# A change to a kernel

A Trainium2 kernel in Tile for eight cores. Each change is traced through the code before it is run; then its result is given, and at the end why.

## The inputs

From the reference program:

~~~python
kernel_name = 'mk_prb_d1_jaxref_r8_9a3f7e'
_drawn_inputs = setup_float32
def setup_float32(seed: int=0):
    np.random.seed(seed)
    _w = jnp.asarray
    def _L0_attn_setup():
        import jax, jax.numpy as jnp
        import numpy as np
        B, S, E, H = (4, 256, 128, 16)
        D = E // H
        def _split_heads(x):
            b, s, _ = x.shape
            return x.reshape(b, s, H, D).transpose(0, 2, 1, 3)
        key = jax.random.key(0)
        ks = jax.random.split(key, 6)
        scale = 1.0 / np.sqrt(E)
        return {'inputs': jax.random.normal(ks[0], (B, S, E), dtype=jnp.float32), 'Wq': jax.random.normal(ks[1], (E, E), dtype=jnp.float32) * scale, 'bq': jnp.zeros((E,), dtype=jnp.float32), 'Wk': jax.random.normal(ks[2], (E, E), dtype=jnp.float32) * scale, 'bk': jnp.zeros((E,), dtype=jnp.float32), 'Wv': jax.random.normal(ks[3], (E, E), dtype=jnp.float32) * scale, 'bv': jnp.zeros((E,), dtype=jnp.float32), 'Wo': jax.random.normal(ks[4], (E, E), dtype=jnp.float32) * scale, 'bo': jnp.zeros((E,), dtype=jnp.float32)}
    _L0_attn_in = _L0_attn_setup()
    def _L0_ffn_setup():
        import jax, jax.numpy as jnp
        import numpy as np
        TOP_K = 2
        key = jax.random.key(0)
        k0, k1, k2, k3, k4 = jax.random.split(key, 5)
        B, S, D, H, E = (4, 256, 128, 256, 8)
        x = jax.random.normal(k0, (B, S, D), dtype=jnp.float32)
        router_w = jax.random.normal(k1, (E, D), dtype=jnp.float32) * D ** (-0.5)
        w_gate = jax.random.normal(k2, (E, D, H), dtype=jnp.float32) * D ** (-0.5)
        w_up = jax.random.normal(k3, (E, D, H), dtype=jnp.float32) * D ** (-0.5)
        w_down = jax.random.normal(k4, (E, H, D), dtype=jnp.float32) * H ** (-0.5)
        return {'x': x, 'router_w': router_w, 'w_gate': w_gate, 'w_up': w_up, 'w_down': w_down}
    _L0_ffn_in = _L0_ffn_setup()
    _d = {'L0_attn_inputs': _L0_attn_in['inputs'], 'L0_attn_Wq': _L0_attn_in['Wq'], 'L0_attn_bq': _L0_attn_in['bq'], 'L0_attn_Wk': _L0_attn_in['Wk'], 'L0_attn_bk': _L0_attn_in['bk'], 'L0_attn_Wv': _L0_attn_in['Wv'], 'L0_attn_bv': _L0_attn_in['bv'], 'L0_attn_Wo': _L0_attn_in['Wo'], 'L0_attn_bo': _L0_attn_in['bo'], 'L0_ffn_router_w': _L0_ffn_in['router_w'], 'L0_ffn_w_gate': _L0_ffn_in['w_gate'], 'L0_ffn_w_up': _L0_ffn_in['w_up'], 'L0_ffn_w_down': _L0_ffn_in['w_down']}
    _x0 = _d['L0_attn_inputs']
    _d['L0_attn_inputs'] = jax.random.normal(jax.random.fold_in(jax.random.key(0), 1), (4, 1024, 128), dtype=_x0.dtype)
    del _x0
    return _d
def setup_float32(seed=0):
    import zlib
    import numpy as np
    out = dict(_drawn_inputs(seed))
    spreads = {'L0_attn_bq': (0.0, 0.8),
     'L0_attn_bk': (0.0, 0.8),
     'L0_attn_bv': (0.0, 0.1),
     'L0_attn_bo': (0.0, 0.1)}
    factors = {}
    for name, (base, spread) in spreads.items():
        noise = np.random.default_rng([zlib.crc32(name.encode()), seed]).standard_normal(out[name].shape)
        drawn = base * np.exp(spread * noise) if base else spread * noise
        out[name] = jnp.asarray(drawn.astype(out[name].dtype))
    for name, factor in factors.items():
        out[name] = (out[name] * factor).astype(out[name].dtype)
    return out
def setup_inputs():
    return {k: jnp.asarray(v).astype(jnp.bfloat16) for k, v in setup_float32(0).items()}
~~~

## The kernel

This version passes the check below.

~~~python
from itertools import zip_longest
import concourse.bass as bass
from concourse import mybir
from concourse.libnrt import (
    PhysicalAddress,
    get_dma_mask_from_physical,
    logical_to_physical_core_id,
)
F32 = mybir.dt.float32
BF16 = mybir.dt.bfloat16
I32 = mybir.dt.int32
ALU = mybir.AluOpType
ACT = mybir.ActivationFunctionType
AX = mybir.AxisListType
SAFE_SCORE = 70.0
def input_shard_spec():
    return {"L0_attn_inputs": (("core_a", "core_b"), "hbm", None)}
def _constants(nc, cp):
    ident = cp.tile([128, 128], BF16, name="ident")
    nc.gpsimd.memset(ident[:], 1.0)
    nc.gpsimd.affine_select(
        out=ident[:], in_=ident[:], compare_op=ALU.is_equal, fill=0.0,
        base=0, pattern=[[-1, 128]], channel_multiplier=1,
    )
    scr = cp.tile([128, 2], F32, name="scr")
    nc.gpsimd.memset(scr[:], 1e-5)
    vext = cp.tile([128, 8, 16, 9], BF16, name="vext")
    nc.gpsimd.memset(vext[:, :, :, 8:9], 1.0)
    recv = cp.tile([128, 8, 512], BF16, name="recv")
    nc.gpsimd.memset(recv[:, 1:8].bitcast(F32), 0.0)
    xnTo = cp.tile([128, 512], BF16, name="xnTo")
    return ident, scr, vext, recv, xnTo
def kernel(tc, ins, outs):
    nc = tc.nc
    out = outs[0]
    x_in = ins["L0_attn_inputs"]
    Wq, Wk, Wv, Wo = (ins["L0_attn_" + n] for n in ("Wq", "Wk", "Wv", "Wo"))
    bq, bk, bv, bo = (ins["L0_attn_" + n] for n in ("bq", "bk", "bv", "bo"))
    rw, wg, wu, wd = (ins["L0_ffn_" + n] for n in ("router_w", "w_gate", "w_up", "w_down"))
    PE, DVE, POOL, SP, ACTE = (
        mybir.EngineType.PE,
        mybir.EngineType.DVE,
        mybir.EngineType.Pool,
        mybir.EngineType.SP,
        mybir.EngineType.Activation,
    )
    INV = 1.0 / (8.0**0.5)
    with (
        tc.sbuf_pool(name="const", bufs=1) as cp,
        tc.sbuf_pool(name="pp", bufs=4) as ppool,
        tc.sbuf_pool(name="hp", bufs=3) as hpool,
        tc.psum_pool(name="ps", bufs=1) as ps,
        tc.psum_pool(name="pw", bufs=1) as pw,
        tc.psum_pool(name="po", bufs=1) as po,
        tc.manual_schedule(),
        tc.collective(
            replica_groups=[list(range(8))],
            shared_outs=[(consts := _constants(nc, cp))[3][:], consts[4][:]], sems=4,
        ) as cc,
    ):
        ident, scr, vext, recv, xnTo = consts
        xs = cp.tile([128, 4, 128], BF16, name="xs")
        x_rows = x_in[0].rearrange("(p j) d -> p j d", j=4)
        nc.sync.dma_start(out=xs[:, 0:2], in_=x_rows[:, 0:2])
        nc.sync.dma_start(out=xs[:, 2:4], in_=x_rows[:, 2:4])
        wqk = cp.tile([128, 2, 128], BF16, name="wqk")
        wg_sb = cp.tile([128, 8, 256], BF16, name="wg_sb")
        nc.sync.dma_start(out=wg_sb[:, 0:4], in_=wg[0:4].rearrange("e d h -> d e h"))
        nc.sync.dma_start(out=wqk[:, 1], in_=Wk[:, :])
        nc.sync.dma_start(out=wqk[:, 0], in_=Wq[:, :])
        bqk = cp.tile([128, 2], BF16, name="bqk")
        nc.sync.dma_start(out=bqk[:, 0:1], in_=bq[:].unsqueeze(1))
        nc.sync.dma_start(out=bqk[:, 1:2], in_=bk[:].unsqueeze(1))
        rw_sb = cp.tile([8, 128], BF16, name="rw_sb")
        nc.sync.dma_start(out=rw_sb[:], in_=rw[:, :])
        nc.sync.dma_start(out=wg_sb[:, 4:8], in_=wg[4:8].rearrange("e d h -> d e h"))
        wvo = cp.tile([128, 2, 128], BF16, name="wvo")
        nc.sync.dma_start(out=wvo[:, 0], in_=Wv[:, :])
        bvo_bc = cp.tile([128, 2, 128], BF16, name="bvo_bc")
        nc.sync.dma_start(out=bvo_bc[:, 0], in_=bv[:].unsqueeze(0).to_broadcast([128, 128]))
        wu_sb = cp.tile([128, 8, 256], BF16, name="wu_sb")
        nc.sync.dma_start(out=bvo_bc[:, 1], in_=bo[:].unsqueeze(0).to_broadcast([128, 128]))
        wd_sb = cp.tile([128, 8, 2, 128], BF16, name="wd_sb")
        ones = cp.tile([128, 512], BF16, name="ones")
        nc.vector.memset(ones[:], 1.0)
        bcol = cp.tile([128, 2], F32, name="bcol")
        nc.scalar.activation(scr[:, 0:1], scr[:, 1:2], ACT.Sqrt)
        idv = ident[:].rearrange("p (g s d) -> p s g d", g=4, s=4)
        km = cp.tile([128, 4], F32, name="km")
        nc.vector.tensor_reduce(out=km[:], in_=idv, axis=AX.XY, op=ALU.add)
        kone = cp.tile([128, 5], F32, name="kone")
        nc.vector.tensor_reduce(out=kone[:, 0:4], in_=idv[:, :, :, 0], axis=AX.X, op=ALU.add)
        nc.vector.tensor_copy(out=kone[:, 4:5], in_=kone[:, 0:1])
        qm = cp.tile([128, 4], F32, name="qm")
        nc.vector.tensor_scalar(
            out=qm[:], in0=kone[:, 1:5], scalar1=-1.0, scalar2=1.0, op0=ALU.mult, op1=ALU.add
        )
        blk = cp.tile([128, 16], F32, name="blk")
        nc.vector.tensor_reduce(
            out=blk[:], in_=ident[:].rearrange("p (h d) -> p h d", d=8), axis=AX.X, op=ALU.add
        )
        warm = ps.tile([128, 2, 512], F32, name="warm", offset=8192)
        for i in range(54):
            nc.tensor.matmul(warm[:, i % 2, 0:64], lhsT=ones[:, 0:128], rhs=ones[:, 0:64], start=True, stop=True)
        stats = cp.tile([128, 4, 6], F32, name="stats")
        mv = cp.tile([128, 4, 2], F32, name="mv")
        rstd = cp.tile([128, 4], F32, name="rstd")
        std = cp.tile([128, 4], F32, name="std")
        xn = cp.tile([128, 4, 128], BF16, name="xn")
        xnTm = cp.tile([128, 512], BF16, name="xnTm")
        xnT = (xnTm, xnTo)
        def ln_stats(a, b):
            for j in range(a, b):
                nc.vector.bn_stats(out=stats[:, j], in_=xs[:, j])
            for j in range(a, b):
                nc.vector.bn_aggr(out=mv[:, j], in_=stats[:, j])
            nc.scalar.activation(std[:, a:b], mv[:, a:b, 1], ACT.Sqrt, bias=scr[:, 1:2])
        def ln_apply(j):
            nc.vector.tensor_scalar(
                out=xn[:, j], in0=xs[:, j], scalar1=mv[:, j, 0:1], scalar2=rstd[:, j : j + 1],
                op0=ALU.subtract, op1=ALU.mult,
            )
        qc = cp.tile([128, 512], BF16, name="qc")
        kc = cp.tile([128, 2, 512], BF16, name="kc")
        qT = cp.tile([128, 4, 512], BF16, name="qT")
        kT = cp.tile([128, 4, 2, 512], BF16, name="kT")
        tg = cp.tile([128, 16, 512], F32, name="tg")
        def xtrans(js, pool, tag):
            tp = pool.tile([128, len(js), 128], BF16, name="tp", tag=tag)
            for i, j in enumerate(js):
                nc.tensor.transpose(tp[:, i], xn[:, j], ident[:])
            return tp
        def proj(i, h, pool, tag):
            w = pool.tile([128, 512], F32, name="w", tag=tag)
            nc.tensor.matmul(w[:], lhsT=wqk[:, i], rhs=xnT[h][:], start=True, stop=True)
            return w
        def wgate(c):
            return wg_sb[:, c // 2, (c % 2) * 128 : (c % 2 + 1) * 128]
        def gate_tanh(c0, nc_, t0, nt, r):
            gp = ps.tile([128, nc_, nt], F32, name="gp", offset=4096 * r)
            for c in range(c0, c0 + nc_):
                nc.tensor.matmul(
                    gp[:, c - c0], lhsT=wgate(c), rhs=xnTm[:, t0 : t0 + nt], start=True, stop=True,
                )
            nc.scalar.activation(tg[:, c0 : c0 + nc_, t0 : t0 + nt], gp[:], ACT.Tanh, scale=0.5)
        def kset(s, h):
            nc.gpsimd.tensor_scalar(
                out=kT[:, s, h], in0=kc[:, h], scalar1=km[:, s : s + 1], scalar2=kone[:, s + 1 : s + 2],
                op0=ALU.mult, op1=ALU.add,
            )
        def qset(s):
            nc.gpsimd.tensor_scalar(
                out=qT[:, s], in0=qc[:], scalar1=qm[:, s : s + 1], scalar2=0.0, op0=ALU.mult, op1=ALU.add
            )
        def bias(dst, w, i, a):
            nc.vector.tensor_scalar(
                out=dst, in0=w[:], scalar1=bcol[:, i : i + 1], scalar2=0.0, op0=ALU.add, op1=ALU.max,
                accum_out=am[:, 0, a : a + 1],
            )
        def lowest(src, a):
            nc.vector.tensor_scalar(
                out=junk[:], in0=src, scalar1=-1.0, scalar2=0.0, op0=ALU.mult, op1=ALU.max,
                accum_out=am[:, 1, a : a + 1],
            )
        def arms():
            for arm in tc.SwitchCoreId([POOL], n=128):
                base = arm.logical - arm.logical % 8
                yield arm, arm.logical % 8, [
                    logical_to_physical_core_id(base + k, arm.node_id_4) % 128 for k in range(8)
                ]
        def swap():
            for arm, r, phys in arms():
                to = PhysicalAddress.from_phys(phys[r ^ 1], node_id=arm.node_id_4)
                cc.remote_dma(
                    xnTo[:], xnTm[:], remote_sem=cc.sems[3], pid=to.pnc, routing_id=to.rid,
                    dma_engine_mask=get_dma_mask_from_physical(phys[r], phys[r ^ 1]),
                )
                cc.wait_entry_barrier(synchronizes=[recv[:], xnTo[:]])
                cc.wait_inc(
                    cc.sems[3], get_dma_mask_from_physical(phys[r ^ 1], phys[r]).bit_count(), acquire=[xnTo[:]]
                )
        def flat(t):
            return t[:].rearrange("p j t -> p (j t)")
        xmT = cp.tile([128, 4, 128], BF16, name="xmT")
        rwT = cp.tile([128, 8], BF16, name="rwT")
        lgc = cp.tile([128, 5, 8], F32, name="lgc")
        lg = cp.tile([128, 4, 8], F32, name="lg")
        mw = cp.tile([128, 4, 8], F32, name="mw")
        mx8 = cp.tile([128, 4, 8], F32, name="mx8")
        rep = cp.tile([128, 4, 8], F32, name="rep")
        sel = cp.tile([128, 4, 8], F32, name="sel")
        th = cp.tile([128, 4, 8], F32, name="th")
        gs = cp.tile([128, 4], F32, name="gs")
        gate = cp.tile([128, 4, 8], BF16, name="gate")
        am = cp.tile([128, 3, 3], F32, name="am")
        junk = cp.tile([128, 512], BF16, name="junk")
        pr = cp.tile([128, 1], F32, name="pr")
        bmax = cp.tile([1, 1], F32, name="bmax")
        okf = cp.tile([1, 1], I32, name="okf")
        def match(j):
            nc.vector.match_replace(out=rep[:, j], in_to_replace=mx8[:, j], in_values=lg[:, j], imm_value=-3.0e38)
        ln_stats(0, 2)
        ln_stats(2, 4)
        nc.gpsimd.tensor_copy(out=bcol[:], in_=bqk[:])
        nc.scalar.activation(scr[:, 0:1], scr[:, 1:2], ACT.Exp)
        nc.vector.reciprocal(rstd[:, 0:2], std[:, 0:2])
        ln_apply(0)
        ln_apply(1)
        nc.vector.reciprocal(rstd[:, 2:4], std[:, 2:4])
        tr = ps.tile([128, 5, 128], BF16, name="tr", offset=0)
        for j in range(4):
            nc.tensor.transpose(tr[:, j], xs[:, j], ident[:])
        ta = xtrans((0, 1), pw, "w")
        ln_apply(2)
        nc.vector.tensor_copy(out=xnTm[:, 0:256], in_=flat(ta))
        ln_apply(3)
        gate_tanh(0, 4, 0, 256, 1)
        tb = xtrans((2, 3), po, "o")
        gate_tanh(4, 4, 0, 256, 2)
        nc.tensor.transpose(tr[:, 4, 0:8], rw_sb[:], ident[0:8, 0:8])
        nc.vector.tensor_copy(out=xnTm[:, 256:512], in_=flat(tb))
        nc.vector.tensor_copy(out=xmT[:], in_=tr[:, 0:4])
        nc.vector.tensor_copy(out=rwT[:], in_=tr[:, 4, 0:8])
        swap()
        ko = proj(1, 0, po, "o")
        cq = proj(0, 0, pw, "w")
        gate_tanh(0, 4, 256, 256, 0)
        bias(kc[:, 0], ko, 1, 1)
        bias(qc[:], cq, 0, 0)
        gate_tanh(4, 4, 256, 256, 1)
        nc.scalar.dma_start(out=wu_sb[:], in_=wu[:].rearrange("e d h -> d e h"))
        gate_tanh(8, 2, 0, 512, 2)
        ko = proj(1, 1, po, "o")
        gate_tanh(10, 2, 0, 512, 0)
        nc.scalar.dma_start(out=wd_sb[:], in_=wd[:].rearrange("e (c p) d -> p e c d", p=128))
        w = pw.tile([128, 5, 8], F32, name="w", tag="w")
        for j in range(4):
            nc.tensor.matmul(w[:, j], lhsT=xmT[:, j], rhs=rwT[:], start=True, stop=True)
        nc.tensor.matmul(w[:, 4], lhsT=ones[:, 0:128], rhs=rwT[:], start=True, stop=True)
        bias(kc[:, 1], ko, 1, 2)
        lowest(kc[:, 0], 1)
        lowest(qc[:], 0)
        lowest(kc[:, 1], 2)
        nc.vector.tensor_tensor(out=am[:, 2], in0=am[:, 0], in1=am[:, 1], op=ALU.max)
        nc.vector.scalar_tensor_tensor(
            out=pr[:], in0=am[:, 2, 1:2], scalar=am[:, 2, 2:3], in1=am[:, 2, 0:1], op0=ALU.max, op1=ALU.mult
        )
        nc.scalar.dma_start(out=wvo[:, 1], in_=Wo[:, :])
        gate_tanh(12, 2, 0, 512, 1)
        gate_tanh(14, 2, 0, 512, 2)
        kset(0, 0)
        qset(0)
        kset(0, 1)
        kset(1, 0)
        qset(1)
        kset(1, 1)
        for s in range(2, 4):
            kset(s, 0)
            qset(s)
            kset(s, 1)
        def churn(at, n):
            nc.tensor.matmul(
                at[:, 0:n], lhsT=ones[:, 0:128], rhs=ones[:, 0:n], start=True, stop=True, skip_group_check=True
            )
        def vproj(h):
            w = (po if h else pw).tile([128, 512], F32, name="w", tag="o" if h else "w")
            for j in range(4):
                nc.tensor.matmul(
                    w[:, j * 128 : (j + 1) * 128], lhsT=xnT[h][:, j * 128 : (j + 1) * 128], rhs=wvo[:, 0],
                    start=True, stop=True,
                )
            return w
        bd_ps = po.tile([1, 16], F32, name="bd_ps", tag="o")
        nc.tensor.matmul(bd_ps[:], lhsT=pr[:], rhs=blk[:], start=True, stop=True)
        nc.vector.reduce_max(out=bmax[:], in_=bd_ps[:], axis=AX.X)
        nc.vector.tensor_scalar(out=okf[:], in0=bmax[:], scalar1=SAFE_SCORE / INV, scalar2=None, op0=ALU.is_le)
        nc.vector.tensor_copy(out=lgc[:], in_=w[:])
        nc.vector.tensor_tensor(
            out=mw[:], in0=mv[:, :, 0].unsqueeze(2).to_broadcast([128, 4, 8]),
            in1=lgc[:, 4].unsqueeze(1).to_broadcast([128, 4, 8]), op=ALU.mult,
        )
        nc.vector.tensor_tensor(out=lg[:], in0=lgc[:, 0:4], in1=mw[:], op=ALU.subtract)
        nc.vector.tensor_tensor(
            out=lg[:], in0=lg[:], in1=rstd[:].unsqueeze(2).to_broadcast([128, 4, 8]), op=ALU.mult
        )
        nc.scalar.activation(th[:], lg[:], ACT.Tanh, scale=0.5)
        def vbias(h, w):
            nc.vector.tensor_tensor(
                out=vext[:, 4 * h : 4 * h + 4, :, 0:8],
                in0=w[:].rearrange("p (b h d) -> p b h d", h=16, d=8),
                in1=bvo_bc[:, 0].rearrange("p (h d) -> p h d", d=8).unsqueeze(1).to_broadcast([128, 4, 16, 8]),
                op=ALU.add,
            )
        gT = cp.tile([8, 512], BF16, name="gT")
        gD = nc.dram_tensor("gD", [8, 512], BF16)
        gB = cp.tile([128, 8, 512], BF16, name="gB")
        xge = cp.tile([128, 8, 512], BF16, name="xge")
        xbo = cp.tile([128, 4, 128], F32, name="xbo")
        def gate_bc():
            w = pw.tile([128, 512], F32, name="w", tag="w")
            w = w[0:8]
            for j in range(4):
                nc.tensor.matmul(
                    w[:, j * 128 : (j + 1) * 128], lhsT=gate[:, j], rhs=ident[:], start=True, stop=True
                )
            nc.vector.tensor_copy(out=gT[:], in_=w)
            nc.sync.dma_start(out=gD[:], in_=gT[:])
            for e in range(0, 8, 4):
                nc.sync.dma_start(
                    out=gB[:, e : e + 4], in_=gD[e : e + 4].unsqueeze(0).to_broadcast([128, 4, 512])
                )
            for e in range(8):
                scale_x(e)
            nc.gpsimd.tensor_tensor(
                out=xbo[:], in0=xs[:], in1=bvo_bc[:, 1].unsqueeze(1).to_broadcast([128, 4, 128]), op=ALU.add
            )
        def scale_x(e):
            nc.gpsimd.tensor_tensor(out=xge[:, e], in0=gB[:, e], in1=xnTm[:], op=ALU.mult)
        hT = cp.tile([128, 16, 512], BF16, name="hT")
        def gm(c):
            w = pw.tile([128, 512], F32, name="w", tag="w")
            nc.tensor.matmul(w[:], lhsT=wgate(c), rhs=xnTm[:], start=True, stop=True)
            nc.vector.scalar_tensor_tensor(
                out=hT[:, c], in0=tg[:, c], scalar=1.0, in1=w[:], op0=ALU.add, op1=ALU.mult
            )
        def up(c):
            w = pw.tile([128, 512], F32, name="w", tag="w")
            nc.tensor.matmul(
                w[:], lhsT=wu_sb[:, c // 2, (c % 2) * 128 : (c % 2 + 1) * 128], rhs=xge[:, c // 2],
                start=True, stop=True,
            )
            nc.vector.tensor_tensor(out=hT[:, c], in0=hT[:, c], in1=w[:], op=ALU.mult)
        res = cp.tile([128, 2, 128], F32, name="res")
        accs = []
        def down_mm(out, j, c, start, stop):
            nc.tensor.matmul(
                out, lhsT=hT[:, c, j * 128 : (j + 1) * 128], rhs=wd_sb[:, c // 2, c % 2],
                start=start, stop=stop, skip_group_check=True,
            )
        def down(j, c, start=False):
            if start:
                accs.append(pw.tile([128, 4, 128], F32, name="acc", tag="w"))
            down_mm(accs[0][:, j], j, c, start, False)
        def beside(p):
            return o_ps[p][:, 288:416].unsqueeze(1) if p == 0 else o_ps[p][:, 256:512].rearrange(
                "p (j d) -> p j d", j=2
            )
        def down_o(p, c):
            for i, j in enumerate(((0,), (2, 3))[p]):
                down_mm(beside(p)[:, i], j, c, False, False)
        def down_o_end(p):
            x = xbo[:, (0, 2)[p] : (1, 4)[p]]
            nc.vector.tensor_tensor(out=x, in0=beside(p), in1=x, op=ALU.add)
        pieces = [(slice(0, 2), slice(0, 128)), (slice(2, 4), slice(0, 64)), (slice(2, 4), slice(64, 128))]
        sizes = [256, 128, 128]
        banks = [
            [(p, s, kb, g) for kb in range(k0, k0 + 512 // sizes[p])]
            for p in range(3) for s in range(4) for k0 in range(0, 8, 512 // sizes[p]) for g in range(4)
        ]
        steps = [banks[i : i + 3] for i in range(0, len(banks), 3)]
        NS = len(steps)
        o_ps = {}
        outb = cp.tile([128, 4, 128], BF16, name="outb")
        at = cp.tile([128, 4, 16, 8], BF16, name="at")
        atT = cp.tile([128, 4, 128], BF16, name="atT")
        def scores(k, st=None, extra=0):
            st = st or ps.tile([128, len(steps[k]), 512], F32, name="st", offset=6144 * (k % 2))
            if extra > 0:
                churn(st[:, 0], min(extra, 512))
            for items in zip_longest(*([(u, i, it) for i, it in enumerate(bank)] for u, bank in enumerate(steps[k]))):
                for u, i, (p, s, kb, g) in filter(None, items):
                    tiles, rows = pieces[p]
                    nc.tensor.matmul(
                        st[:, u, i * sizes[p] : (i + 1) * sizes[p]].rearrange("p (j r) -> p j r", j=2),
                        lhsT=kT[32 * g : 32 * g + 32, s, kb // 4, (kb % 4) * 128 : (kb % 4 + 1) * 128],
                        rhs=qT[32 * g : 32 * g + 32, s].rearrange("p (j r) -> p j r", j=4)[:, tiles, rows],
                        start=True, stop=True,
                    )
            return st
        busy = ps.tile([128, 512], F32, name="busy", offset=0)
        churn(busy, 512)
        for h in (1, 0):
            vbias(h, vproj(h))
        ahead_st = [scores(0), ps.tile([128, 3, 512], F32, name="st", offset=6144)]
        def top_two():
            for j in range(4):
                nc.vector.max(out=mx8[:, j], in_=lg[:, j])
            nc.vector.memset(mx8[:, :, 2:8], 3.0e38)
            for j in range(4):
                match(j)
        top_two()
        ok = nc.values_load(okf[0:1, 0:1], engines=[PE, DVE], min_val=0, max_val=1)
        with tc.If(ok == 0, preferred_fallthrough_block=False):
            for j in range(4):
                nm = hpool.tile([128, 4, 4, 32], BF16, name="nm")
                nc.vector.memset(nm[:], 0.0)
                for h in range(16):
                    g, s = divmod(h, 4)
                    r = 8 * ((s + 1) % 4)
                    sc = ahead_st[h % 2][:, 0:2]
                    for kk in range(2):
                        nc.tensor.matmul(
                            sc[:, kk],
                            lhsT=qT[32 * g : 32 * g + 32, s, j * 128 : (j + 1) * 128],
                            rhs=kT[32 * g : 32 * g + 32, s, kk],
                            start=True, stop=True,
                        )
                    nc.vector.tensor_reduce(
                        out=nm[:, s, g, r : r + 1], in_=sc, axis=AX.XY, op=ALU.max, negate=True,
                    )
                nt = ahead_st[1][:, 2, 0:256].bitcast(BF16).rearrange("p (s t) -> p s t", s=4)
                for s in range(4):
                    nc.tensor.transpose(nt[:, s], nm[:, s].rearrange("p g c -> p (g c)"), ident[:])
                nc.vector.tensor_tensor(
                    out=qT[:, :, j * 128 : (j + 1) * 128], in0=qT[:, :, j * 128 : (j + 1) * 128],
                    in1=nt, op=ALU.add,
                )
            scores(0, ahead_st[0])
        scores(1, ahead_st[1])
        def last_of_two(s, kb, g):
            return s % 2 and kb == 7 and g == 3
        def pvmul(p, s, kb, g, pt):
            nj, j0 = sizes[p] // 128, (0, 2, 3)[p]
            fresh = p not in o_ps
            if fresh:
                o_ps[p] = po.tile([128, 512], F32, name="o_ps", tag="o")
            o4 = o_ps[p][:, 0 : 144 * nj].rearrange("p (j h d) -> p j h d", j=nj, h=16)
            h = 4 * g + s
            for j in range(nj):
                nc.tensor.matmul(
                    o4[:, j, h], lhsT=pt[:, j * 128 : (j + 1) * 128], rhs=vext[:, kb, h],
                    start=fresh, stop=(s == 3 and kb == 7 and g == 3 and j == nj - 1),
                    skip_group_check=True,
                )
                fresh = False
            if last_of_two(s, kb, g):
                o = o_ps[p][:, 0 : 144 * nj].rearrange("p (x f t d) -> p x f t d", f=2, t=2, d=9)[:, :, s // 2]
                a = at[:, j0 : j0 + nj].rearrange("p j h d -> p (j h d)").rearrange(
                    "p (x f t d) -> p x f t d", f=2, t=2, d=8
                )[:, :, s // 2]
                rl = hpool.tile([128, 4 * nj, 2, 1], F32, name="rl")
                nc.vector.reciprocal(rl[:], o[:, :, :, 8:9])
                nc.vector.tensor_tensor(
                    out=a, in0=o[:, :, :, 0:8], in1=rl[:].to_broadcast([128, 4 * nj, 2, 8]), op=ALU.mult
                )
                if p < 2 and s == 3:
                    down_o_end(p)
        def attr(p):
            j0, nj = (0, 2, 3)[p], sizes[p] // 128
            atp = pw.tile([128, nj, 128], BF16, name="atp", tag="w")
            for j in range(nj):
                nc.tensor.transpose(atp[:, j], at[:, j0 + j].rearrange("p h d -> p (h d)"), ident[:])
            nc.vector.tensor_copy(out=atT[:, j0 : j0 + nj], in_=atp[:])
        def finish(p):
            tiles, rows = pieces[p]
            q0, n = (0, 256, 384)[p], sizes[p] // 2
            aT = atT[:].rearrange("p j t -> p (j t)")
            acc = accs[0][rows, tiles]
            for j in range(2):
                nc.tensor.matmul(
                    acc[:, j], lhsT=aT[:, q0 + j * n : q0 + (j + 1) * n], rhs=wvo[:, 1],
                    start=False, stop=False, skip_group_check=True,
                )
            nc.vector.tensor_tensor(out=outb[rows, tiles], in0=acc, in1=xbo[rows, tiles], op=ALU.add)
        rhl = cp.tile([128, 2, 2, 128], BF16, name="rhl")
        def split():
            tiles, rows = pieces[2]
            nc.vector.tensor_tensor(out=res[rows], in0=accs[0][rows, tiles], in1=xbo[rows, tiles], op=ALU.add)
            nc.vector.tensor_copy(out=rhl[rows, 0], in_=res[rows])
            nc.vector.tensor_tensor(out=rhl[rows, 1], in0=res[rows], in1=rhl[rows, 0], op=ALU.subtract)
        def finish_base():
            rows = pieces[2][1]
            last = [ps.tile([128, 128], F32, name="last", offset=4096 + 2048 * j) for j in range(2)]
            for j in range(2):
                for i in range(2):
                    nc.tensor.matmul(
                        last[j][rows], lhsT=ident[rows, rows], rhs=rhl[rows, i, j], start=i == 0, stop=False
                    )
            return last
        def finish_last(last):
            rows = pieces[2][1]
            aT = atT[:].rearrange("p j t -> p (j t)")
            for j in range(2):
                nc.tensor.matmul(
                    last[j][rows], lhsT=aT[:, 384 + j * 64 : 448 + j * 64], rhs=wvo[:, 1],
                    start=False, stop=True,
                )
            nc.vector.tensor_copy(out=outb[rows, 2], in_=last[0][rows])
            nc.scalar.copy(out=outb[rows, 3], in_=last[1][rows])
        ov = out[:].rearrange("b (h p j) d -> p (b h) (j d)", h=2, p=128, j=4)
        def gather(p):
            tiles, rows = pieces[p]
            cols = slice(tiles.start * 128, tiles.stop * 128)
            mine = outb[:].rearrange("p j d -> p (j d)")[rows, cols]
            nc.sync.dma_start(out=ov[rows, 0, cols], in_=mine)
            for arm, r, phys in arms():
                masks = [get_dma_mask_from_physical(phys[k], phys[0]) for k in range(8)]
                if r == 0:
                    cc.wait_inc(
                        cc.sems[p], sum(m.bit_count() for m in masks[1:]), acquire=[recv[rows, :, cols]]
                    )
                else:
                    to = PhysicalAddress.from_phys(phys[0], node_id=arm.node_id_4)
                    cc.remote_dma(
                        recv[rows, r, cols], mine,
                        remote_sem=cc.sems[p], pid=to.pnc, routing_id=to.rid, dma_engine_mask=masks[r],
                    )
            cuts = (64, 112, 128) if p == 2 else (rows.start, rows.stop)
            for lo, hi in zip(cuts, cuts[1:]):
                nc.sync.dma_start(out=ov[lo:hi, 1:8, cols], in_=recv[lo:hi, 1:8, cols])
        def gates():
            nc.vector.tensor_scalar(out=th[:], in0=th[:], scalar1=1.0, scalar2=0.5, op0=ALU.add, op1=ALU.mult)
            nc.vector.tensor_tensor(out=sel[:], in0=rep[:], in1=lg[:], op=ALU.not_equal)
            nc.vector.tensor_tensor(out=th[:], in0=th[:], in1=sel[:], op=ALU.mult)
            nc.vector.reduce_sum(out=gs[:], in_=th[:], axis=AX.X)
            nc.vector.tensor_scalar(out=gs[:], in0=gs[:], scalar1=1e-10, scalar2=2.0, op0=ALU.add, op1=ALU.mult)
            nc.vector.reciprocal(gs[:], gs[:])
            nc.vector.tensor_tensor(
                out=gate[:], in0=th[:], in1=gs[:].unsqueeze(2).to_broadcast([128, 4, 8]), op=ALU.mult
            )
        def idle(*ns):
            w = pw.tile([128, 512], F32, name="w", tag="w")
            for n in ns:
                churn(w, n)
        late, early, done = {0: [(idle, 512, 512, 512)], 1: [(gate_bc,)]}, {}, {}
        units = [(gm, c) for c in range(7)] + [(up, c) for c in range(7)] + [(gm, 7), (up, 7)]
        units += [(gm, c) for c in range(8, 16)] + [(up, c) for c in range(8, 12)] + [(attr, 0)]
        units += [(up, c) for c in range(12, 16)] + [(attr, 1)]
        for k, (f, c) in enumerate(units, 2):
            late[k] = [(f, c)]
            if f is up:
                done[c] = k
        FIRST = k + 1
        side = []
        for p, ks in enumerate((range(2, 23), range(25, 33))):
            left = list(range(16))
            for k in ks:
                for c in [c for c in left if done[c] + 1 < k][: 1 + p * (k % 2)]:
                    early.setdefault(k, []).append((down_o, p, c))
                    left.remove(c)
            side += [(j, c) for c in left for j in ((0,), (2, 3))[p]]
        side += [(1, c) for c in range(16)]
        side = [(down, j, c, False) for j, c in sorted(side, key=lambda u: (u[0] > 1, u[1]))]
        side[0] = side[0][:3] + (True,)
        cut = [i for i, u in enumerate(side) if u[1] > 1][0]
        side[cut:cut] = [(finish, 0), (gather, 0), "next"]
        side += [(finish, 1), (gather, 1), (split,)]
        spare = {
            k: 832 - sum({gm: 512, up: 512, gate_bc: 512, down_o: 128 + 128 * (a[:1] == [1])}.get(f, 0) for f, *a in late[k] + early.get(k, []))
            for k in range(1, FIRST)
        }
        print(NS, FIRST, len(side), done, {k: len(v) for k, v in early.items()})
        def run(items, budget):
            while items and budget > 0:
                it = items.pop(0)
                if it == "next":
                    return
                it[0](*it[1:])
                budget -= it[0] is down
        def soon(items, budget):
            n = 0
            for it in items:
                if it == "next" or n == budget:
                    break
                n += it[0] is down
            return n
        gates()
        todo = []
        for k in range(NS):
            st = ahead_st[k]
            n = len(steps[k])
            pt = ppool.tile([128, n, 512], BF16, name="pt", tag="p")
            nc.scalar.activation(pt[:], st[:, 0:n], ACT.Exp, scale=INV)
            if 1 <= k < NS - 1:
                ahead_st.append(scores(k + 1, None, spare.get(k) or 832 - 128 * soon(side, 8) * (k >= FIRST)))
            for f, *a in early.get(k, []):
                f(*a)
            while todo:
                it = todo.pop(0)
                pvmul(*it)
                if last_of_two(*it[1:4]):
                    break
            for u, bank in enumerate(steps[k]):
                for i, it in enumerate(bank):
                    n = sizes[it[0]]
                    todo.append((*it, pt[:, u, i * n : (i + 1) * n]))
            for f, *a in late.get(k, []):
                f(*a)
            if k == NS - 1:
                base = finish_base()
            if k >= FIRST:
                run(side, 8)
        assert not side
        for it in todo:
            pvmul(*it)
        attr(2)
        finish_last(base)
        gather(2)
~~~

## The check

Each version is built for the chip and then run in the instruction-level simulator with its race detector on. The run must end, and the outputs must be finite and agree with the reference within bounds. A version can fail by a data race, a semaphore race, a deadlock, NaN or inf, wrong values, a read of memory that it has not written, or a refusal by the build. The simulator fills memory that was never written with NaN and refuses most reads of bytes that still belong to an earlier tile. Tile gives a tile its slot at its first write; tiles of one tag take their slots in the order in which the code first writes them, while other ready work may be reordered; a deadlock over slots is found when the kernel is built.

## Change 1, to the kernel above

~~~diff
--- before.py
+++ after.py
@@ -24,8 +24,9 @@
     )
     scr = cp.tile([128, 2], F32, name="scr")
     nc.gpsimd.memset(scr[:], 1e-5)
-    vext = cp.tile([128, 8, 16, 9], BF16, name="vext")
-    nc.gpsimd.memset(vext[:, :, :, 8:9], 1.0)
+    vext = [cp.tile([128, 4, 16, 9], BF16, name="vext%d" % h) for h in range(2)]
+    for v in vext:
+        nc.gpsimd.memset(v[:, :, :, 8:9], 1.0)
     recv = cp.tile([128, 8, 512], BF16, name="recv")
     nc.gpsimd.memset(recv[:, 1:8].bitcast(F32), 0.0)
     xnTo = cp.tile([128, 512], BF16, name="xnTo")
@@ -286,7 +287,7 @@
         nc.scalar.activation(th[:], lg[:], ACT.Tanh, scale=0.5)
         def vbias(h, w):
             nc.vector.tensor_tensor(
-                out=vext[:, 4 * h : 4 * h + 4, :, 0:8],
+                out=vext[h][:, :, :, 0:8],
                 in0=w[:].rearrange("p (b h d) -> p b h d", h=16, d=8),
                 in1=bvo_bc[:, 0].rearrange("p (h d) -> p h d", d=8).unsqueeze(1).to_broadcast([128, 4, 16, 8]),
                 op=ALU.add,
@@ -379,8 +380,8 @@
             return st
         busy = ps.tile([128, 512], F32, name="busy", offset=0)
         churn(busy, 512)
-        for h in (1, 0):
-            vbias(h, vproj(h))
+        vw = [vproj(h) for h in (1, 0)][::-1]
+        ok = nc.values_load(okf[0:1, 0:1], engines=[PE, DVE], min_val=0, max_val=1)
         ahead_st = [scores(0), ps.tile([128, 3, 512], F32, name="st", offset=6144)]
         def top_two():
             for j in range(4):
@@ -388,8 +389,6 @@
             nc.vector.memset(mx8[:, :, 2:8], 3.0e38)
             for j in range(4):
                 match(j)
-        top_two()
-        ok = nc.values_load(okf[0:1, 0:1], engines=[PE, DVE], min_val=0, max_val=1)
         with tc.If(ok == 0, preferred_fallthrough_block=False):
             for j in range(4):
                 nm = hpool.tile([128, 4, 4, 32], BF16, name="nm")
@@ -428,7 +427,7 @@
             h = 4 * g + s
             for j in range(nj):
                 nc.tensor.matmul(
-                    o4[:, j, h], lhsT=pt[:, j * 128 : (j + 1) * 128], rhs=vext[:, kb, h],
+                    o4[:, j, h], lhsT=pt[:, j * 128 : (j + 1) * 128], rhs=vext[kb // 4][:, kb % 4, h],
                     start=fresh, stop=(s == 3 and kb == 7 and g == 3 and j == nj - 1),
                     skip_group_check=True,
                 )
@@ -564,7 +563,10 @@
                     break
                 n += it[0] is down
             return n
+        vbias(0, vw[0])
+        top_two()
         gates()
+        vbias(1, vw[1])
         todo = []
         for k in range(NS):
             st = ahead_st[k]
~~~

### Trace

1. Hunks in order. (a) `_constants`: `vext` becomes a list of two `[128, 4, 16, 9]` BF16 tiles in pool `const`, each with its column 8 set by `nc.gpsimd.memset`. (b) `vbias` writes `vext[h][:, :, :, 0:8]`. (c) The two `vproj` calls are collected in `vw`, with no `vbias` between them, and `values_load` moves ahead of `scores(0)`. (d) `top_two()` and the old `values_load` leave the place before the `If`. (e) `pvmul` reads `vext[kb // 4][:, kb % 4, h]`. (f) Before the main loop DVE now gets `vbias(0, vw[0])`, `top_two()`, `gates()`, `vbias(1, vw[1])`. The PSUM tags involved are "w" in `pw` and "o" in `po`, one bank each.

2. Hunk (a): are the two tiles distinct, and does the tuple keep its order? The names are "vext0" and "vext1", so the default naming gives two slots in the pool with `bufs=1`. Bytes per partition are 4·16·9·2 = 1152 each, 2304 together, as before. The return is still `ident, scr, vext, recv, xnTo`, so `consts[3][:]` is `recv` and `consts[4][:]` is `xnTo`; the collective never indexes the list. Column 8 of all four blocks is set in each tile by `for v in vext`, so all 8·16 ones exist.

3. Hunk (b): shapes. The output `vext[h][:, :, :, 0:8]` is [128, 4, 16, 8]. `in0` is `w[:]` of 512 columns viewed as b=4, h=16, d=8. `in1` is broadcast to [128, 4, 16, 8]. One input is in PSUM and the other in SBUF, which VectorE allows, and the output is BF16 in SBUF, so the PSUM write rule does not apply.

4. Hunk (c): could the list reversal swap the halves? `[vproj(h) for h in (1, 0)]` gives [tile for h=1, tile for h=0]; `[::-1]` gives [h=0, h=1]. So `vw[0]` is from `pw` tag "w", computed with `xnT[0]` = `xnTm`, and `vw[1]` is from `po` tag "o", computed with `xnTo`. `vbias(0, vw[0])` fills `vext[0]` and `vbias(1, vw[1])` fills `vext[1]`. The old layout put h=0 in blocks 0-3 and h=1 in blocks 4-7, so the pairing is right.

5. Hunk (e): indices. For kb=0 the read is `vext[0][:, 0, h]`; kb=3 gives `vext[0][:, 3, h]`; kb=4 gives `vext[1][:, 0, h]`; kb=7 gives `vext[1][:, 3, h]`. Each has shape [128, 9], as before, and matches `o4[:, j, h]` with nine columns. Keys in `scores` use `kT[..., kb // 4, (kb % 4) * 128 ...]`, the same split of halves, so values and scores stay paired.

6. Slots of tag "o". First writes in code order are `bd_ps`, then `vproj(1)`, then `o_ps[0]`. `vproj(1)` can begin once `reduce_max` has read `bd_ps`, an earlier DVE instruction. The h=1 tile now lives until `vbias(1, vw[1])`. Does anything claim "o" in between? The `If` body allocates only `nm` from `hpool`; `scores(1, ahead_st[1])` uses an existing tile; the loop at k=0 has an empty `todo`, so no `pvmul` runs. `o_ps[0]` is first written at k=1, in `while todo`, after `vbias(1, ...)` in code. PE waits there for a DVE instruction which itself waits on nothing that follows it.

7. Slots of tag "w". First writes in order: the logits `w`, released by `tensor_copy(out=lgc[:], in_=w[:])`; then `vproj(0)`; then `idle` at k=0 through `late[0]`; then `gate_bc` at k=1. `idle` calls `churn(w, 512)`, which must wait for `vbias(0, vw[0])`. That is the first DVE operation after the `If` and needs only `vproj(0)` and `bvo_bc`. No cycle closes: `vproj(0)` precedes the `If` on PE.

8. Could the `If` create a wait in a circle? On DVE the queue is now: logits arithmetic, the load of `ok`, the `If`, `vbias(0)`, `top_two`, `gates`, `vbias(1)`. On PE it is: `vproj(1)`, `vproj(0)`, the load, `scores(0)`, the `If`, `scores(1)`, `idle`. Inside the branch DVE needs PE matmuls into `ahead_st` and PE needs DVE reductions of the same iteration; neither needs `vw` to be freed. The PE load waits for `okf`, which depends on `pr` and `bd_ps`, both issued before `vproj(1)`. Ends without a loop.

9. Moved `values_load`: who writes `okf` first? `nc.vector.tensor_scalar(out=okf[:], ...)` stands ahead of the `lgc` copy, so the write precedes the load in code. The load on DVE is now closer to the write on the same engine; the Trainium skill says the pipeline flush alone does not make that safe, so a semaphore is needed. Tile tracks the read of `okf[0:1, 0:1]` and generates the semaphore; no critical section encloses these lines. `ok` is used only by `tc.If(ok == 0, ...)`.

10. `top_two` moved after the `If`: do its consumers follow? It reads `lg`, written before the branch, and writes `mx8` and `rep`. The branch touches `nm`, `qT`, `ahead_st` and `ident` only. `gates()` reads `rep` in `sel`, after `match(j)` in DVE order. `th` is read by the ACT tanh's consumer, `gates`, which was already after the `If`. `gate` is first used in `gate_bc` at k=1, still later.

11. PSUM banks: can PE write a bank while DVE reads it? `ps` with offsets up to 6144 + 3·2048 = 12288 takes six banks, and `pw` and `po` take one each, eight in all. During `vbias(0)` DVE reads the `pw` bank; the next PE writer is `idle`, gated by slot release. During `vbias(1)` DVE reads the `po` bank; the next PE writer is `pvmul` of step 0, gated likewise. `busy`, `scores(0)` and `scores(1)` lie in `ps`. The Trainium skill warns about bank and quadrant collisions, and different banks avoid them.

12. First, middle and last trips of the readers of `vext`. At k=1 the first `pvmul` items come from step 0, with kb from 0 and g 0-3; both `vbias` calls were emitted earlier, so PE waits on their DVE ticks. At a middle k only reads of `vext` occur. The last items after the loop read the same tiles. There is no rewrite of `vext` in the loop, so no later overwrite can race.

13. Early `down_o` for p=0 begins at k=11 and writes beside `o_ps[0]`, which exists after k=1's `pvmul`, as its start flag clears the bank once with `fresh`. This change alters neither that order nor the flags. `spare`, `late` and `side` counts do not involve `vext` or `vw`.

14. Weighing. No lost write, swapped half, unfreed slot or unordered read was found. The riskiest new access is holding `vw[1]` in the only slot of tag "o" across the `If` while the loop's `o_ps[0]` waits for it; `vbias(1, vw[1])` ahead of `todo = []` closes it, since `pvmul` runs first at k=1. What remains is how ticks of `vproj` before the branch are waited for after it, which the printed lines leave to Tile. The forecast is a pass.

Verdict before the run: it passes the check (chance of passing: 90 in 100).

### Result

The version passed the check.

## Why change 1 passed

A near version deadlocked:

~~~text
concourse.bass_interp.DeadlockException: Deadlock detected!
Tile vext_120 (needed by I-122, InstMemset from kernel.py::29) is waiting for a slot of tag 'vext' (without tag= or offset=, a tile's tag is its name) of pool 'const' (bufs=1); all of that tag's slots are held by vext_119.
If the tiles on a line above must be live at the same time, raise bufs= for their tag or give some of them another tag.
Core 0, ins I-124, InstMemset from kernel.py::31 deadlocked waiting for instruction I-122, InstMemset from kernel.py::29 to start in instruction I-124
[cut]
~~~

From that version to this one:

~~~diff
--- before.py
+++ after.py
@@ -25,5 +25,5 @@
     scr = cp.tile([128, 2], F32, name="scr")
     nc.gpsimd.memset(scr[:], 1e-5)
-    vext = [cp.tile([128, 4, 16, 9], BF16, name="vext") for _ in range(2)]
+    vext = [cp.tile([128, 4, 16, 9], BF16, name="vext%d" % h) for h in range(2)]
     for v in vext:
         nc.gpsimd.memset(v[:, :, :, 8:9], 1.0)
~~~

The easiest place to break is the split of `vext` into two tiles in a pool with `bufs=1`. Both halves must be live together: `pvmul` reads `vext[kb // 4]` with kb from 0 to 7 through the whole loop. The line `name="vext%d" % h` gives each tile its own name, and without `tag=` or `offset=` the name is the tag, so each has its own slot.

The near version differs only there, with `name="vext"` twice. Its message says that tile `vext_120` waits for a slot of tag 'vext' of pool 'const' (bufs=1), all held by `vext_119`. The first tile is still read in the loop, by matmuls that need Pool's `kset` and `qset`, which `tc.manual_schedule()` keeps behind the memset of the second, so its slot cannot come free; instruction I-124 then waits for I-122. That the name is the tag stands in the message.

The other risk is the longer life of the two `vproj` results. `vbias(0, vw[0])` precedes `idle`, the next user of tag "w", and `vbias(1, vw[1])` precedes the first `pvmul`, at k=1, the next user of tag "o". Neither waits for that next user, so both slots are released. The reversal `[::-1]` keeps `vw[h]` with `vext[h]`.

On a chip. No chip run of this version is shown, and a pass in the simulator leaves that open.

The trace in hindsight. The forecast was right. Step 2 decided it: distinct names give two slots, and the near version's message confirms this.

Step 10 is false in "The branch touches `nm`, `qT`, `ahead_st` and `ident` only": its matmuls also read `kT`. None of these is `lg`, `mx8` or `rep`, so the conclusion stands. Step 12 is false where it gives the items of step 0 "kb from 0 and g 0-3": step 0 is the first three banks, with kb 0 and 1 and g 0 to 2, and g=3 comes in step 1. Both `vbias` calls still come first.

Recounted: 1152 bytes per tile, 2304 together, eight PSUM banks. The pass settles, for the checker, the doubt in step 14 about waits across the `If`, which rested on Tile's unseen handling.

To carry over. When one tile is split into several that stay live together in a `bufs=1` pool, check that each has its own name or tag, or its own `offset=`, or raise `bufs=` for their tag. When the reading of a PSUM tile in a `bufs=1` pool is delayed, check that it still precedes the next first write under that tag in code, or that it waits on neither that write nor anything behind it.
